# A change to a kernel

A Trainium2 kernel in Tile for eight cores. Each change is traced through the code before it is run; then its result is given, and at the end why.

## The inputs

From the reference program:

~~~python
kernel_name = 'mk_xattn_ffn_d2_seqx_r4_aa91db'
~~~

The reference program's inputs, by name, type and shape, before any split over the cores:

~~~text
x: bfloat16 [4, 512, 256]
ctx_1024: bfloat16 [4, 1024, 256]
L0_xattn_cos: bfloat16 [1024, 32]
L0_xattn_sin: bfloat16 [1024, 32]
L0_xattn_ln_lat_g: bfloat16 [256]
L0_xattn_ln_lat_b: bfloat16 [256]
L0_xattn_ln_ctx_g: bfloat16 [256]
L0_xattn_ln_ctx_b: bfloat16 [256]
L0_xattn_Wq: bfloat16 [256, 1024]
L0_xattn_Wkv: bfloat16 [256, 2048]
L0_xattn_Wo: bfloat16 [1024, 256]
L0_xattn_bo: bfloat16 [256]
L0_ffn_router_w: bfloat16 [8, 256]
L0_ffn_router_b: bfloat16 [8]
L0_ffn_expert_w: bfloat16 [8, 256, 256]
L0_ffn_expert_b: bfloat16 [8, 256]
L1_xattn_Wq: bfloat16 [256, 16, 64]
L1_xattn_bq: bfloat16 [16, 64]
L1_xattn_Wk: bfloat16 [256, 16, 64]
L1_xattn_bk: bfloat16 [16, 64]
L1_xattn_Wv: bfloat16 [256, 16, 64]
L1_xattn_bv: bfloat16 [16, 64]
L1_xattn_Wo: bfloat16 [16, 64, 256]
L1_xattn_bo: bfloat16 [256]
L1_ffn_Wq: bfloat16 [256, 512]
L1_ffn_Wk: bfloat16 [256, 512]
L1_ffn_Ws: bfloat16 [256, 40]
L1_ffn_Wd: bfloat16 [256, 40]
L1_ffn_Wv: bfloat16 [5, 256, 64]
L1_ffn_Wo: bfloat16 [5, 64, 256]
~~~

## The kernel

This version passes the check below. Parts that the changes do not touch are left out, as marked.

~~~python
import concourse.bass as bass
import concourse.tile as tile
from concourse import mybir
from concourse import replica_groups as RG
from concourse.masks import make_identity
BF = mybir.dt.bfloat16
F32 = mybir.dt.float32
U32 = mybir.dt.uint32
AF = mybir.ActivationFunctionType
ALU = mybir.AluOpType
AX = mybir.AxisListType
POOL = mybir.EngineType.Pool
EPS = 1e-5
CLIP_LO = 1.670170079024566e-05
CLIP_HI = 59874.14171519782
SAFE_LO, SAFE_HI = 1e-30, 1e25
def input_shard_spec():
    return {
        "x": (("core_a", "core_b"), "hbm", None),
        "ctx_1024": (("core_a", "core_b"), "hbm", None),
        "L0_xattn_cos": ("hbm", None),
        "L0_xattn_sin": ("hbm", None),
    }
def _route(arm, to_rank):
    node = getattr(arm, "node_id_4", 0)
    base = arm.logical - arm.logical % 8
    s = RG.logical_to_physical_core_id(arm.logical, node)
    d = RG.logical_to_physical_core_id(base + to_rank, node)
    a = RG.CoreAddress.from_physical(d)
    return dict(pid=a.pnc, routing_id=a.rid, dma_engine_mask=RG.get_dma_mask_from_physical(s, d))
def _engines(rank_from, rank_to):
    s = RG.logical_to_physical_core_id(rank_from, 0)
    d = RG.logical_to_physical_core_id(rank_to, 0)
    return bin(RG.get_dma_mask_from_physical(s, d)).count("1")
def kernel(tc, ins, outs):
    nc = tc.nc
    ins = {k: v[:] for k, v in ins.items()}
    PE, ACT, DVE, PL, SP = nc.tensor, nc.scalar, nc.vector, nc.gpsimd, nc.sync
# ... lines 39 to 41 left out
    with contextlib.ExitStack() as es:
        W = es.enter_context(tc.sbuf_pool(name="w", bufs=1))
        R = es.enter_context(tc.sbuf_pool(name="r", bufs=3))
        ps = es.enter_context(tc.psum_pool(name="ps", bufs=2))
        es.enter_context(tc.manual_schedule())
        def wt(name, shape, dt=BF, tag=None):
            return W.tile(shape, dt, name=name, tag=tag or name, bufs=1)
        def pm(name, tag):
            return ps.tile([128, 512], F32, name=name, tag=tag, bufs=1)
        def pmb(name, tag):
            return ps.tile([128, 1024], BF, name=name, tag=tag, bufs=1)
        vec = wt("vec", [32, 128])
        vrow, flat, r0 = {}, {}, 0
        for nm in ("L0_xattn_ln_ctx_g", "L0_xattn_ln_ctx_b", "L0_xattn_ln_lat_g", "L0_xattn_ln_lat_b", "L1_xattn_bq", "L1_xattn_bk", "L1_xattn_bv"):
# ... lines 56 to 59 left out
        vecl = wt("vecl", [24, 128])
        def vload(eng, nm):
            n = flat[nm].shape[0]
            if vrow[nm] < 8:
                eng.dma_start(out=vec[vrow[nm]:vrow[nm] + n, :], in_=flat[nm])
            else:
                eng.dma_start(out=vecl[vrow[nm] - 8:vrow[nm] - 8 + n, :], in_=flat[nm])
# ... lines 67 to 76 left out
        for nm in ("L0_xattn_ln_ctx_g", "L0_xattn_ln_ctx_b", "L0_xattn_ln_lat_g", "L0_xattn_ln_lat_b"):
# ... lines 78 to 85 left out
        def load_w(name, src, cols):
            t = wt(name, [128, 2, cols])
            SP.dma_start(out=t[:], in_=src.rearrange("(k p) f -> p k f", p=128))
            return t
# ... lines 90 to 97 left out
        for nm in ("L1_xattn_bk", "L1_xattn_bq", "L1_xattn_bv"):
# ... lines 99 to 109 left out
        wsd = wt("wsd", [128, 2, 80])
# ... lines 111 to 121 left out
        def late_weights():
            late["wq1"] = a = wt("wq1", [128, 2, 1024], tag="wq")
            SP.dma_start(out=a[:], in_=ins["L1_xattn_Wq"].rearrange("(k p) h f -> p k (h f)", p=128))
            late["wo1"] = b = wt("wo1", [128, 8, 256], tag="wks")
            SP.dma_start(out=b[:], in_=ins["L1_xattn_Wo"].rearrange("(n a) k f -> (a k) n f", a=2))
        gat = wt("gat", [128, 8, 2, 256])
        ident = wt("ident", [128, 128])
# ... lines 129 to 144 left out
        tri = wt("tri", [128, 5, 5])
        PL.memset(tri[:], 1.0)
        PL.affine_select(out=tri[:], in_=tri[:], compare_op=ALU.is_gt, fill=0.0, base=0, pattern=[[1, 5], [-1, 5]], channel_multiplier=0)
        def keep_warm(n, tag, bufs=1):
            if bufs == 1:
                wu = pm("wu", tag)[:]
            else:
                wu = ps.tile([128, 2, 512], F32, name="wu", tag=tag, bufs=bufs)[:, 0, :]
            for _ in range(n):
                PE.matmul(wu, wz[:, 0:128], wz[:], start=True, stop=True)
# ... lines 155 to 175 left out
        def send(dst, src):
            s = cc.sems[sem_no[0]]
            sem_no[0] += 1
            for arm in tc.SwitchCoreId([POOL], n=128):
                cc.remote_dma(dst[:], src[:], remote_sem=s, **_route(arm, (arm.logical % 8) ^ 1))
            pending.append((dst, s))
        def recv(dst):
            while any(d is dst for d, _ in pending):
                d, s = pending.popleft()
                cc.wait_inc(s, _engines(0, 1), acquire=[d[:]])
        def rsqrt(var, n, name, scale=1.0, eps=0):
            y = R.tile([128, n], F32, name=name + "y", tag=f"ny{n}")
            ACT.activation(out=y[:], in_=var, func=AF.Ln, scale=scale, bias=epsc[:, eps:eps + 1])
            ACT.activation(out=y[:], in_=y[:], func=AF.Exp, scale=-0.5)
            return y
        def stats(mv, src, n):
            for i in range(n):
                st = R.tile([128, 6], F32, name="st", tag="st", bufs=4)
                DVE.bn_stats(out=st[:], in_=src(i))
                DVE.bn_aggr(out=mv[:, i, :], in_=st[:])
        def ln_gen(src, name, res, lag=True):
            mv = R.tile([128, 1, 2], F32, name=name + "mv", tag="mv1")
            stats(mv, lambda i: src, 1)
            yield NEXT
            r = rsqrt(mv[:, :, 1], 1, name)
            if lag:
                yield NEXT
            xn = R.tile([128, 256], BF, name=name + "xn", tag="xn")
            DVE.tensor_scalar(out=xn[:], in0=src, scalar1=mv[:, 0, 0:1], scalar2=r[:, 0:1], op0=ALU.subtract, op1=ALU.mult)
            res.append(xn)
            yield 0
        def transpose2(xn, tag):
            p = pmb("pT", tag)
            for k in range(2):
                PE.transpose(p[:, k * 128:(k + 1) * 128], xn[:, k * 128:(k + 1) * 128], ident[:])
            return p
        def evac2(p):
            t = R.tile([128, 2, 128], BF, name="xnT", tag="xnT")
            DVE.tensor_copy(t[:], p[:, 0:256].rearrange("p (k t) -> p k t", k=2))
            return t
# ... lines 216 to 229 left out
        def vcol(nm, k):
            return vc[:, vrow[nm] + k:vrow[nm] + k + 1]
        wks = wt("wks", [128, 2, 1024], tag="wks")
        def swap_halves(hf, e0, e1):
            cols = slice(hf * 512, (hf + 1) * 512)
            for q, eng in ((0, e0), (1, e1)):
                for k in range(2):
                    o = wks[:, k, cols].rearrange("p (h t f) -> p h t f", t=2, f=32)[:, :, q, :]
                    i_ = wkv0[:, k, cols].rearrange("p (h t f) -> p h t f", t=2, f=32)[:, :, 1 - q, :]
                    eng(o, i_)
        lnx = []
        for i in range(2):
            lnx.append(R.tile([128, 256], BF, name="ln", tag="xn"))
# ... lines 243 to 245 left out
        pr = ps.tile([128, 2, 1024], BF, name="pr", tag="sc", bufs=2)
# ... lines 247 to 263 left out
        pl_ = ps.tile([128, 2, 1024], BF, name="pl", tag="sc", bufs=2)
# ... lines 265 to 272 left out
        def flush():
            while evq:
                evq.popleft()[1]()
        def nb():
            banks.append(banks.pop(0))
            t = banks[-1]
            while any(b == t for b, _ in evq):
                evq.popleft()[1]()
            return t
        def k0_task(pr_):
            t = []
            for i, w_ in enumerate((wkv0, wks)):
# ... lines 285 to 288 left out
                def ev(i=i, p_=p_):
                    t.append(R.tile([128, 512], BF, name=f"t{i}", bufs=2))
                    DVE.tensor_tensor(out=t[i][:], in0=p_[:], in1=ropeT[:, i, :], op=ALU.mult)
                    if i == 1:
                        (DVE if pr_ < 2 else PL).tensor_tensor(out=k0o[pr_ // 2][:, pr_ % 2, :], in0=t[0][:], in1=t[1][:], op=ALU.add)
                        if pr_ % 2 == 1:
                            send(k0r[pr_ // 2], k0o[pr_ // 2])
# ... lines 296 to 301 left out
        def q0_task(g):
            tag = nb()
            p = pm("pq0", tag)
            for j in range(2):
                pr_ = 2 * g + j
                for k in range(2):
                    PE.matmul(p[:, j * 256:(j + 1) * 256], wq0[:, k, pr_ * 128:(pr_ + 1) * 128], latT[:, k, :], start=(k == 0), stop=(k == 1))
            evq.append((tag, lambda: ACT.copy(q0[g][:], p[:].rearrange("p (j t) -> p j t", j=2))))
            yield 0.53
        def copier():
            return ACT.copy if side[0] == "A" else DVE.tensor_copy
        def v_task(dst, rem, lhs, w, off, hh, engs):
            for i in range(4):
                tag = nb()
                p = pm("pv_", tag)
                for k in range(2):
                    PE.matmul(p[:], lhs(k)[:, i * 128:(i + 1) * 128], w[:, k, off + hh * 512:off + (hh + 1) * 512], start=(k == 0), stop=(k == 1))
                def ev(i=i, p=p):
                    (engs or copier())(dst[hh][:, i, :, 0:64], p[:].rearrange("p (h f) -> p h f", f=64))
                    if i == 3:
                        send(rem[hh], dst[hh])
                evq.append((tag, ev))
                yield 0.53
        NEXT = "next slot"
        held = {}
        lanes = {"chain": deque(), "bulk": deque()}
        tasks = {}
        class Task:
            def __init__(self, name, gen, lane):
                self.gen, self.lane, self.done, self.name, self.flushed = gen, lane, False, name, False
                tasks[name] = self
                lanes[lane].append(self)
        def step(lane):
            q = lanes[lane]
            while q:
                try:
                    c = next(q[0].gen)
                    held[lane] = c == NEXT
                    return c
                except StopIteration:
                    q[0].done = True
                    q.popleft()
            return None
        def is_done(nm):
            if nm[0] == "k":
                return nm[1] in qready if isinstance(nm, tuple) else tasks[nm].done
            if isinstance(nm, tuple):
                return tasks[f"chain1_{nm[1]}"].done
            return tasks[nm].done
        def ensure(names):
            for nm in names:
                if isinstance(nm, tuple):
                    for _ in range(200):
                        if is_done(nm):
                            break
                        step("chain")
                    assert is_done(nm), nm
            names = [nm for nm in names if not isinstance(nm, tuple)]
            names = [nm for nm in names if not tasks[nm].flushed]
            for nm in names:
                t = tasks[nm]
                n = 0
                while not t.done:
                    step(t.lane)
                    n += 1
                    assert n < 200, nm
            if any(tasks[nm].lane == "bulk" for nm in names):
                flush()
                for t in tasks.values():
                    t.flushed = t.done
        class Slot:
            def __init__(self, scores, cols, clip, pv, post, needs, needs_pv, rv=()):
                self.scores, self.cols, self.clip, self.pv, self.post = scores, cols, clip, pv, post
                self.needs, self.needs_pv, self.rv = needs, needs_pv, rv
                self.s = self.P = self.post2 = None
        def emit_scores(sl):
            ensure(sl.needs)
            sl.s = ps.tile([128, 2, 512], F32, name="s", tag="sc", bufs=2)
            sl.scores(sl.s)
        def emit_exp(sl):
            sl.P = R.tile([128, 2, 512], BF, name="P", tag="P", bufs=4)
            n = sl.cols
            ACT.activation(out=sl.P[:, :, 0:n], in_=sl.s[:, :, 0:n], func=AF.Exp, scale=0.125)
        def emit_clip(sl):
            if sl.clip:
                DVE.tensor_scalar(out=sl.P[:], in0=sl.P[:], scalar1=CLIP_LO, scalar2=CLIP_HI, op0=ALU.max, op1=ALU.min)
        def chain_step():
            if held.get("chain"):
                held["chain"] = False
            else:
                step("chain")
        def pipeline(slots, events, rate, stop):
            N = stop
            def at(n, f):
                if 0 <= n < N:
                    f(slots[n])
            def pv(sl):
                ensure(sl.needs_pv)
                sl.pv(sl.P)
            def post(sl):
                if sl.post:
                    sl.post()
            emit_scores(slots[0])
            emit_scores(slots[1])
            for m in range(0, N, 2):
                for n in (m, m + 1):
# ... lines 408 to 411 left out
                flush()
                for t in tasks.values():
                    t.flushed = t.done
                at(m - 2, pv)
                chain_step()
# ... lines 417 to 423 left out
                for _ in range(k - k // 2):
                    step("bulk")
                chain_step()
                at(m, emit_clip)
                at(m + 1, emit_clip)
                emit_scores(slots[m + 2])
                emit_scores(slots[m + 3])
                for _ in range(k // 2):
                    step("bulk")
                chain_step()
        on = [[wt(f"on{L}_{t}", [128, 16, 64]) for t in range(2)] for L in range(2)]
        normed = set()
        rcs = [[wt(f"rcs{L}_{t}", [128, 16 if L < 2 else 8], F32) for t in range(2)] for L in range(3)]
        def check_sums(rc, n):
            ok = R.tile([128, 16], F32, name="ok", bufs=1)[:, 0:n]
            DVE.tensor_scalar(out=ok, in0=rc, scalar1=SAFE_LO, scalar2=None, op0=ALU.is_ge)
            DVE.scalar_tensor_tensor(out=ok, in0=rc, scalar=SAFE_HI, in1=ok, op0=ALU.is_le, op1=ALU.mult)
            okr = R.tile([128, 1], BF, name="okr", bufs=2)
            DVE.tensor_reduce(out=okr[:], in_=ok, axis=AX.X, op=ALU.min)
            return okr
        def count_ok(okr, tag):
            p = pm("pok", tag)
            PE.matmul(p[0:1, 0:1], okr[:], onec[:], start=True, stop=True)
            return p
        def flag_bad(p):
            flag = R.tile([1, 1], I32, name="flag", bufs=2)
            DVE.tensor_scalar(out=flag[:], in0=p[0:1, 0:1], scalar1=127.5, scalar2=None, op0=ALU.is_lt)
            return flag
        def load_flag(flag):
            return nc.values_load(flag[:], min_val=0, max_val=1)
        def safe_head(q, ks, vs, dst, tags, tagT):
            nb_ = len(ks)
            sc_ = [pm(f"ss{i}", tags[i]) for i in range(nb_)]
            mx = R.tile([128, 2], F32, name="smx", bufs=1)
            for i in range(nb_):
                w = 512 // len(ks[i])
                for c, k in enumerate(ks[i]):
                    PE.matmul(sc_[i][:, c * w:(c + 1) * w], q, k, start=True, stop=True)
                DVE.tensor_reduce(out=mx[:, i:i + 1], in_=sc_[i][:], axis=AX.X, op=ALU.max)
            if nb_ == 2:
                DVE.tensor_reduce(out=mx[:, 0:1], in_=mx[:], axis=AX.X, op=ALU.max)
            DVE.tensor_scalar(out=mx[:, 0:1], in0=mx[:, 0:1], scalar1=-0.125, scalar2=None, op0=ALU.mult)
            P = wt("sP", [128, 2, 512], tag="v0o0")
            for i in range(nb_):
                ACT.activation(out=P[:, i, :], in_=sc_[i][:], func=AF.Exp, scale=0.125, bias=mx[:, 0:1])
            pT = pmb("spT", tagT)
            for b in range(4 * nb_):
                PE.transpose(pT[:, b * 128:(b + 1) * 128], P[:, b // 4, (b % 4) * 128:(b % 4 + 1) * 128], ident[:])
            PT = wt("sPT", [128, 1024], tag="v0o1")
            DVE.tensor_copy(PT[:, 0:512 * nb_], pT[:, 0:512 * nb_])
            o = pm("so", tags[0])
            for b in range(4 * nb_):
                PE.matmul(o[:, 0:65], PT[:, b * 128:(b + 1) * 128], vs[b], start=(b == 0), stop=(b == 4 * nb_ - 1))
            DVE.reciprocal(out=mx[:, 1:2], in_=o[:, 64:65])
            DVE.tensor_scalar(out=dst, in0=o[:, 0:64], scalar1=mx[:, 1:2], scalar2=None, op0=ALU.mult)
        def padded_q():
            qz = wt("qz", [128, 2, 128], tag="cn")
            DVE.memset(qz[:], 0.0)
            return qz
        def pad_q(qz, q, j):
            for h in range(2):
                rows = slice(64 * h, 64 * h + 64)
                DVE.tensor_copy(qz[rows, h, :], q[rows, bass.ds(j, 1), :].rearrange("p a t -> p (a t)"))
        def safe1(t, xo):
# ... lines 488 to 497 left out
            oT = R.tile([128, 8, 128], BF, name="oT", tag="oT", bufs=1)
# ... lines 499 to 504 left out
        def attn_slots(L, order, q, ko, kr, vo, vr, kneed, vneed):
# ... lines 506 to 510 left out
            for pair, t, g in order:
                def scores(s, pair=pair, t=t, g=g):
                    kt = (kr if g else ko)[pair // 2]
                    if g:
                        recv(kt)
                    for i in range(4):
                        for h in range(2):
                            rows = slice(64 * h, 64 * h + 64)
                            PE.matmul(s[:, h, i * 128:(i + 1) * 128], kt[rows, pair % 2, i * 128:(i + 1) * 128], q(pair, t)[rows], start=True, stop=True)
                def pv(P, pair=pair, t=t, g=g):
                    key = (pair // 2, t)
                    first = key not in banks
                    if first:
                        banks[key] = ps.tile([128, 4, 65], F32, name="o", tag="o", bufs=1)
                    o = banks[key]
                    vt = (vr if g else vo)[pair // 4]
                    if g:
                        recv(vt)
                    left[key] -= 1
                    for i in range(4):
                        for h in range(2):
                            PE.matmul(o[:, 2 * (pair % 2) + h, :], P[:, h, i * 128:(i + 1) * 128], vt[:, i, (pair % 4) * 2 + h, :], start=first and i == 0 and h == 0, stop=(g == 1 and i == 3), skip_group_check=True)
                def post(pair=pair, t=t):
                    key = (pair // 2, t)
                    if left[key] or (L, t, pair // 2) in normed:
                        return
                    normed.add((L, t, pair // 2))
                    o = banks[key]
                    rc = rcs[L][t][:, 4 * (pair // 2):4 * (pair // 2) + 4]
                    DVE.reciprocal(out=rc, in_=o[:, :, 64])
                    DVE.tensor_tensor(out=on[L][t][:, 4 * (pair // 2):4 * (pair // 2) + 4, :], in0=o[:, :, 0:64], in1=rc.unsqueeze(2).to_broadcast([128, 4, 64]), op=ALU.mult)
# ... lines 542 to 562 left out
        def oproj(L, t, wo, bias, resid, tagT, tagO, res):
            oT = R.tile([128, 8, 128], BF, name="oT", tag="oT", bufs=1)
            po = None
            for g in range(4):
                while (L, t, g) not in normed:
                    yield 0.0
                if L == 1 and g == 3:
                    okr = check_sums(rcs[1][t][:], 16)
                p = pmb("oTp", tagT)
                for j in range(2):
                    pr_ = 2 * g + j
                    PE.transpose(p[:, j * 128:(j + 1) * 128], on[L][t][:, 2 * pr_:2 * pr_ + 2, :].rearrange("p h f -> p (h f)"), ident[:])
                if L == 1 and g == 3:
                    cnt = count_ok(okr, "m2")
                yield 0.14
                DVE.tensor_copy(oT[:, 2 * g:2 * g + 2, :], p[:, 0:256].rearrange("p (k t) -> p k t", k=2))
                if tagO != tagT or g == 3:
                    if L == 1 and g == 3:
                        flag = flag_bad(cnt)
                    if po is None:
                        po = pm("po", tagO)
                        PE.matmul(po[:, 0:256], ones[:], bias()[:], start=True, stop=False)
                    for k in (range(2 * g, 2 * g + 2) if tagO != tagT else range(8)):
                        PE.matmul(po[:, 0:256], oT[:, k, :], wo()[:, k, :], start=False, stop=(k == 7))
                    yield 0.3 if tagO != tagT else NEXT
            xo = R.tile([128, 256], F32, name="xo", tag="xres", bufs=4)
            DVE.tensor_tensor(out=xo[:], in0=po[:, 0:256], in1=resid(), op=ALU.add)
            res.append(xo)
            if L == 1:
                bad = load_flag(flag)
                with tc.If(bad != 0, preferred_fallthrough_block=False):
                    safe1(t, xo)
        x1, x2, x3 = [[], []], [[], []], [[], []]
        def moe(t):
# ... lines 597 to 609 left out
            lg = R.tile([128, 8], F32, name="lg")
            DVE.tensor_copy(lg[:], pl[:, 0:8])
            mx = R.tile([128, 8], F32, name="mx")
            DVE.max(out=mx[:], in_=lg[:])
            nm_ = R.tile([128, 1], F32, name="nm")
            DVE.tensor_scalar(out=nm_[:], in0=mx[:, 0:1], scalar1=-1.0, scalar2=None, op0=ALU.mult)
            ix = R.tile([128, 8], U32, name="ix")
            DVE.max_index(out=ix[:], in_max=mx[:], in_values=lg[:])
            ixf = R.tile([128, 1], F32, name="ixf")
            DVE.tensor_copy(ixf[:], ix[:, 0:1])
            yield NEXT
            ex = R.tile([128, 8], F32, name="ex")
            sm = R.tile([128, 1], F32, name="sm")
# ... lines 623 to 625 left out
            cwb = R.tile([128, 8], BF, name="cwb")
# ... lines 627 to 630 left out
            cwT = R.tile([8, 128], BF, name="cwT")
# ... lines 632 to 652 left out
            x2_ = R.tile([128, 256], F32, name=nm + "x2", tag="xres", bufs=4)
# ... lines 654 to 674 left out
            def ev():
                if side[0] == "A":
                    ACT.activation(out=k1o[pr_ // 2][:, pr_ % 2, :], in_=p[:], func=AF.Identity, bias=vcol("L1_xattn_bk", pr_))
                else:
                    DVE.tensor_scalar(out=k1o[pr_ // 2][:, pr_ % 2, :], in0=p[:], scalar1=vcol("L1_xattn_bk", pr_), scalar2=None, op0=ALU.add)
                if pr_ % 2 == 1:
                    send(k1r[pr_ // 2], k1o[pr_ // 2])
# ... lines 682 to 705 left out
        def chain0(t):
            yield from oproj(0, t, lambda: wo0, lambda: bo0, lambda: xin[:, t, :], "m0", "m1", x1[t])
            yield from moe(t)
            yield from q1_gen(t)
        bo1v = wt("bo1v", [1, 256])
        def bias1_task():
            bvb = wt("bvb", [128, 8])
            DVE.tensor_copy(bvb[:], vc[:, vrow["L1_xattn_bv"]:vrow["L1_xattn_bv"] + 8])
            tag = nb()
            p = pm("pbo", tag)
            for k in range(8):
                PE.matmul(p[0:1, 0:256], bvb[:, k:k + 1], late["wo1"][:, k, :], start=(k == 0), stop=(k == 7))
            evq.append((tag, lambda: DVE.tensor_tensor(out=bo1v[:], in0=p[0:1, 0:256], in1=bo1[:], op=ALU.add)))
            yield 1.05
        qf = {}
        qready = set()
        dgs = {}
        def dgt(t):
            big = wt(f"dg{t}", [128, 6, 5, 128], tag="AB"[t])
            sm_ = [wt(f"dg{t}_{i}", [128, 5, 128], tag=f"k0o{2 * t + i}") for i in range(2)]
            dgs[t] = lambda h: big[:, h] if h < 6 else sm_[h - 6][:]
            return dgs[t]
        mo = [wt(f"mo{t}", [128, 8, 5], F32) for t in range(2)]
        def top2(l, out, name, eng):
            n = l.shape[1]
            G, E = (R.tile([128, 16, 5, 5], BF, name=name + c, tag="G", bufs=2)[:, 0:n] for c in "GE")
            other = l.unsqueeze(2).to_broadcast([128, n, 5, 5])
            me = l.unsqueeze(3).to_broadcast([128, n, 5, 5])
            DVE.tensor_tensor(out=G, in0=other, in1=me, op=ALU.is_gt)
            DVE.tensor_tensor(out=E, in0=other, in1=me, op=ALU.is_equal)
            eng.tensor_tensor(out=E, in0=E, in1=tri[:].unsqueeze(1).to_broadcast([128, n, 5, 5]), op=ALU.mult)
            eng.tensor_tensor(out=G, in0=G, in1=E, op=ALU.add)
            rk = R.tile([128, n, 5], F32, name=name + "rk", tag=f"rk{n}", bufs=1)
            if eng is DVE:
                DVE.reduce_sum(out=rk[:], in_=G, axis=AX.X)
            else:
                eng.tensor_tensor(out=rk[:], in0=G[:, :, :, 0], in1=G[:, :, :, 1], op=ALU.add)
                for i in range(2, 5):
                    eng.tensor_tensor(out=rk[:], in0=rk[:], in1=G[:, :, :, i], op=ALU.add)
                for _ in range(4):
                    yield 0
            DVE.tensor_scalar(out=out, in0=rk[:], scalar1=1.5, scalar2=None, op0=ALU.is_lt)
        def ffn_gen(t, tb):
            nm = f"f{t}"
            xr = []
            yield from ln_gen(x3[t][0][:], nm, xr, t == 0)
            p = transpose2(xr[0], "m0")
            if t == 0:
                yield 0
            xT = evac2(p)
            if t == 0:
                yield 0
            pk = pm(nm + "pk", "m1")
            for j in range(4):
                for k in range(2):
                    PE.matmul(pk[:, j * 128:(j + 1) * 128], wkf[:, k, j * 128:(j + 1) * 128], xT[:, k, :], start=(k == 0), stop=(k == 1))
            pg = pm(nm + "pg", "m0")
            for k in range(2):
                PE.matmul(pg[:, 0:80], xT[:, k, :], wsd[:, k, :], start=(k == 0), stop=(k == 1))
            pq = pm(nm + "pq", "m2")
            for j in range(4):
                for k in range(2):
                    PE.matmul(pq[:, j * 128:(j + 1) * 128], wqf[:, k, j * 128:(j + 1) * 128], xT[:, k, :], start=(k == 0), stop=(k == 1))
            px = pg[:, 128:448]
            for k in range(2):
                PE.matmul(px, xT[:, k, :], wvf[:, k].rearrange("p e f -> p (e f)"), start=(k == 0), stop=(k == 1))
            if t == 0:
                yield NEXT
            ACT.copy(kfo[t][:], pk[:].rearrange("p (j t) -> p j t", j=4))
            send(kfr[t], kfo[t])
            gl = R.tile([128, 2, 8, 5], F32, name="gl")
            DVE.tensor_copy(gl[:], pg[:, 0:80].rearrange("p (a h e) -> p a h e", a=2, e=5))
            qf[t] = wt(f"qf{t}", [128, 4, 128], tag=f"q0_{t}")
            DVE.tensor_copy(qf[t][:], pq[:].rearrange("p (j t) -> p j t", j=4))
            qready.add(t)
            sg = R.tile([128, 8, 5], F32, name="sg")
            ACT.activation(out=sg[:], in_=gl[:, 0], func=AF.Exp, scale=-1.0)
            xv = R.tile([128, 5, 64], BF, name="xv", bufs=2)
            ACT.copy(xv[:], px.rearrange("p (e f) -> p e f", e=5))
            yield 0
            mv_ = R.tile([128, 8, 5], F32, name="mv_")
            ge = PL if t == 0 else DVE
            if t == 0:
                both = R.tile([128, 16, 5], F32, name="both", bufs=1)
                yield from top2(gl[:].rearrange("p a h e -> p (a h) e"), both[:], nm + "vo", ge)
                DVE.tensor_copy(mv_[:], both[:, 0:8])
                DVE.tensor_copy(mo[t][:], both[:, 8:16])
            else:
                yield from top2(gl[:, 0], mv_[:], nm + "v", ge)
            DVE.tensor_scalar(out=sg[:], in0=sg[:], scalar1=1.0, scalar2=None, op0=ALU.add)
            DVE.reciprocal(out=sg[:], in_=sg[:])
            wv = R.tile([128, 8, 5], BF, name="wv")
            ge.tensor_tensor(out=wv[:], in0=sg[:], in1=mv_[:], op=ALU.mult)
            yield 0
            tmp = R.tile([128, 5, 8, 64], BF, name="tmpv", bufs=1)
            for e in (4, 3, 0, 1, 2):
                (PL if e >= 3 else DVE).tensor_tensor(out=tmp[:, e], in0=xv[:, e, :].unsqueeze(1).to_broadcast([128, 8, 64]), in1=wv[:, :, e].unsqueeze(2).to_broadcast([128, 8, 64]), op=ALU.mult)
                if t == 0 and e < 3:
                    yield 0
            if t == 1:
                yield from top2(gl[:, 1], mo[t][:], nm + "o", ge)
            else:
                yield 0
            dg = dgt(t)
            def diag(eng, h):
                if eng is PL:
                    PL.tensor_tensor(out=dg(h), in0=ident[:].unsqueeze(1).to_broadcast([128, 5, 128]), in1=mo[t][:, h, :].unsqueeze(2).to_broadcast([128, 5, 128]), op=ALU.mult)
                else:
                    for e in range(5):
                        eng.tensor_scalar(out=dg(h)[:, e, :], in0=ident[:], scalar1=mo[t][:, h, e:e + 1], scalar2=None, op0=ALU.mult)
            if t == 1:
                diag(PL, 2)
            yield 0
            pvv = pm(nm + "pvv", "m0")
            for e in range(5):
                PE.matmul(pvv[:], ident[:], tmp[:, e].rearrange("p h f -> p (h f)"), start=(e == 0), stop=(e == 4))
            if t == 0:
                yield NEXT
            DVE.tensor_copy(vfo[t][:, :, 0:64], pvv[:].rearrange("p (h f) -> p h f", f=64))
            send(vfr[t], vfo[t])
            if t == 0:
                for h in range(8):
                    diag(PL, h)
            else:
                diag(PL, 3)
                for h in (0, 1, 6):
                    diag(DVE, h)
                yield 0
                for h in (4, 5):
                    diag(PL, h)
        def late_diag():
            for h in (7,):
                for e in range(5):
                    ACT.mul(dgs[1](h)[:, e, :], ident[:], mo[1][:, h, e:e + 1])
        def chain1(t, tagO, tb):
            yield from oproj(1, t, lambda: late["wo1"], lambda: bo1v, lambda: x2[t][0][:], "m0", "m1", x3[t])
            yield from ffn_gen(t, tb)
        fbank = {}
        def ffn_slot(units):
            def scores(s):
                for u, (pair, t, kh) in enumerate(units):
                    recv(kfr[kh])
                    for i, kt in enumerate((kfo[kh], kfr[kh])):
                        for h in range(2):
                            rows = slice(64 * h, 64 * h + 64)
                            c = (2 * u + i) * 128
                            PE.matmul(s[:, h, c:c + 128], kt[rows, pair, :], qf[t][rows, pair, :], start=True, stop=True)
            def bank(pair, t):
                key = t if pair < 3 else 2
                return key, (2 * pair if pair < 3 else 2 * t)
            def pv(P):
                for u, (pair, t, kh) in enumerate(units):
                    key, c = bank(pair, t)
                    first = key not in fbank
                    if first:
                        fbank[key] = ps.tile([128, 6, 65], F32, name=f"fo{key}", tag=("o", "m2", "m1")[key], bufs=1)
                    o = fbank[key]
                    recv(vfr[kh])
                    for i, vt in enumerate((vfo[kh], vfr[kh])):
                        for h in range(2):
                            b = (2 * u + i) * 128
                            PE.matmul(o[:, c + h, :], P[:, h, b:b + 128], vt[:, 2 * pair + h, :], start=first and i == 0 and h == 0, stop=(kh == 1 and i == 1), skip_group_check=True)
            need = [("k", kh) for _, _, kh in units] + [("k", t) for _, t, _ in units]
            return Slot(scores, 256 * len(units), False, pv, None, need, [("v", kh) for _, _, kh in units])
        def ffn_norm(t):
            for key, c, h0, n in ((t, 0, 0, 6), (2, 2 * t, 6, 2)):
                o = fbank[key]
                rc = rcs[2][t][:, h0:h0 + n]
                DVE.reciprocal(out=rc, in_=o[:, c:c + n, 64])
                DVE.tensor_tensor(out=nf[t][:, h0:h0 + n, :], in0=o[:, c:c + n, 0:64], in1=rc.unsqueeze(2).to_broadcast([128, n, 64]), op=ALU.mult)
        nf = [wt(f"nf{t}", [128, 8, 64]) for t in range(2)]
        zrow = wt("zrow", [1, 384])
        PL.memset(zrow[:], 0.0)
        yout = wt("yout", [128, 2, 256])
        def mixed(t, tag):
            p = pm(f"pcT{t}", tag)
            PE.matmul(p[:, 0:384], zrow[:, 0:128], zrow[:, 0:384], start=True, stop=False, skip_group_check=True)
            return p
        def mix(p, t, heads):
            for h in heads:
                w, d = nf[t][:, h, :], dgs[t](h)
                last = h == heads[-1]
                PE.matmul(p[0:64, 0:256], w, d[:, 0:2, :].rearrange("p e t -> p (e t)"), start=False, stop=last, skip_group_check=True)
                PE.matmul(p[64:128, 0:256], w, d[:, 2:4, :].rearrange("p e t -> p (e t)"), start=False, stop=last, skip_group_check=True)
                PE.matmul(p[0:64, 256:384], w, d[:, 4, :], start=False, stop=last, skip_group_check=True)
        def safe_ffn(t):
            qz = padded_q()
            with tc.For_i(0, 4, 1) as j:
                pad_q(qz, qf[t], j)
                for h in range(2):
                    ks = [[kt[kh][:, bass.ds(j, 1), :].rearrange("p a s -> p (a s)") for kh in range(2) for kt in (kfo, kfr)]]
                    vs = [vt[kh][:, bass.ds(2 * j + h, 1), :].rearrange("p a f -> p (a f)") for kh in range(2) for vt in (vfo, vfr)]
                    safe_head(qz[:, h, :], ks, vs, nf[t][:, bass.ds(2 * j + h, 1), :].rearrange("p a f -> p (a f)"), ("o",), "m0")
            p = mixed(t, "m0")
            mix(p, t, range(8))
            project(t, p, "o")
        def project(t, p, tag):
            cT = R.tile([128, 3, 128], BF, name="cT")
            ACT.copy(cT[:, 0:2, :], p[:, 0:256].rearrange("p (b t) -> p b t", b=2))
            DVE.tensor_copy(cT[0:64, 2, :], p[0:64, 256:384])
            po = pm("pfo", tag)
            for b in range(3):
                n = 128 if b < 2 else 64
                PE.matmul(po[:, 0:256], cT[0:n, b, :], wof[0:n, b, :], start=(b == 0), stop=(b == 2))
            DVE.tensor_tensor(out=yout[:, t, :], in0=po[:, 0:256], in1=x3[t][0][:], op=ALU.add)
        def ffn_out(t):
            s = cc.sems[16 + t]
            for arm in tc.SwitchCoreId([POOL], n=128):
                cc.remote_dma(gat[:, arm.logical % 8, t, :], yout[:, t, :], remote_sem=s, **_route(arm, 0))
        def out_store(t):
            total = sum(_engines(r, 0) for r in range(8))
            for arm in tc.SwitchCoreId([POOL], n=128):
                if arm.logical % 8 == 0:
                    cc.wait_inc(cc.sems[16 + t], total, acquire=[gat[:, :, t, :]])
            SP.dma_start(out=outs[0].rearrange("b (h p n) f -> p (b h) n f", h=2, n=2)[:, :, t, :], in_=gat[:, :, t, :])
# ... lines 921 to 923 left out
        for _ in q0_task(0):
# ... lines 925 to 927 left out
        def v0_task(hh, engs):
            return v_task(v0o, v0r, lambda k: ctxnTk[k], wkv0, 1024, hh, engs)
        def v1_task(hh, engs):
            return v_task(v1o, v1r, lambda k: ctxT["t"][:, k, :], wv1, 0, hh, engs)
        def late_task():
            late_weights()
            yield 0
        def set_banks(l):
            banks[:] = l
        set_banks(["m0", "m1", "m2"])
        for nm, g in [("v0_0", v0_task(0, None)), ("k0_2", k0_task(2)), ("k0_3", k0_task(3)), ("q0_1", q0_task(1)),
                      ("k0_4", k0_task(4)), ("q0_2", q0_task(2)), ("k0_5", k0_task(5)), ("v0_1", v0_task(1, ACT.copy)),
                      ("k0_6", k0_task(6)), ("k0_7", k0_task(7)), ("q0_3", q0_task(3)), ("late", late_task()),
                      ("moew", moe_w_task()), ("ctxT", ctxT_task())]:
# ... lines 942 to 951 left out
        slots = attn_slots(0, order0, lambda p, t: q0[p // 2][:, p % 2, t * 128:(t + 1) * 128], k0o, k0r, v0o, v0r,
                           lambda p, t: [f"k0_{p | 1}", f"q0_{p // 2}"], lambda p: [f"v0_{p // 4}"])
# ... lines 954 to 958 left out
        def at_L0B():
            set_banks(["m2"])
            Task("chain0_0", chain0(0), "chain")
            for nm, g in [("k1_0", k1_task(0)), ("k1_1", k1_task(1)), ("v1_0", v1_task(0, None)), ("k1_2", k1_task(2)), ("k1_3", k1_task(3)),
                          ("k1_4", k1_task(4)), ("k1_5", k1_task(5)), ("v1_1", v1_task(1, None)), ("k1_6", k1_task(6)), ("k1_7", k1_task(7)),
                          ("bias1", bias1_task())]:
                Task(nm, g, "bulk")
        def at_L1A():
            Task("chain0_1", chain0(1), "chain")
        def at_L1B():
            Task("chain1_0", chain1(0, "m0", "m0"), "chain")
            Task("chain1_1", chain1(1, "m1", "m1"), "chain")
        events = {14: [lambda: ensure(["k0_7", "late"]), at_L0B], 20: [at_L1A], 40: [at_L1B]}
        pipeline(slots, events, lambda n: 18 if n == 0 else 4 if n < 14 else 2, 62)
        def ex(n):
            emit_exp(slots[n])
        def sco(n):
            emit_scores(slots[n])
        def pv(n):
            ensure(slots[n].needs_pv)
            slots[n].pv(slots[n].P)
            if slots[n].post:
                slots[n].post()
        def chain():
            step("chain")
        ensure(["chain1_0"])
        ex(62)
        pv(60)
        chain()
        pv(61)
        chain()
        ex(63)
        pv(62)
        sco(64)
        ex(64)
        pv(63)
        chain()
        sco(65)
        ex(65)
        chain()
        pv(64)
        chain()
        chain()
        keep_warm(2, "m2")
        chain()
        sco(66)
        ex(66)
        pv(65)
        sco(67)
        ex(67)
        pv(66)
        chain()
        chain()
        sco(68)
        ex(68)
        sco(69)
        ex(69)
        chain()
        sco(70)
        ex(70)
        sco(71)
        ex(71)
        late_diag()
        keep_warm(4, "m0")
        pv(67)
        chain()
        pv(68)
        ffn_norm(0)
        for n in (69, 70, 71):
            pv(n)
        ffn_norm(1)
        okr = [check_sums(rcs[2][t][:], 8) for t in range(2)]
        p0 = mixed(0, "m0")
        mix(p0, 0, range(8))
        cnt = count_ok(okr[0], "o")
        flag = flag_bad(cnt)
        project(0, p0, "o")
        p1 = mixed(1, "m2")
        mix(p1, 1, (0, 1, 6, 2, 3, 4, 5, 7))
        bad = load_flag(flag)
        with tc.If(bad != 0, preferred_fallthrough_block=True):
            safe_ffn(0)
        ffn_out(0)
        cnt = count_ok(okr[1], "o")
        flag = flag_bad(cnt)
        project(1, p1, "m1")
        bad = load_flag(flag)
        with tc.If(bad != 0, preferred_fallthrough_block=True):
            safe_ffn(1)
        ffn_out(1)
        out_store(0)
        out_store(1)
~~~

## The check

Each version is built for the chip and then run in the instruction-level simulator with its race detector on. The run must end, and the outputs must be finite and agree with the reference within bounds. A version can fail by a data race, a semaphore race, a deadlock, NaN or inf, wrong values, a read of memory that it has not written, or a refusal by the build. The simulator fills memory that was never written with NaN and refuses most reads of bytes that still belong to an earlier tile. Tile gives a tile its slot at its first write; tiles of one tag take their slots in the order in which the code first writes them, while other ready work may be reordered; a deadlock over slots is found when the kernel is built.

## Change 1, to the kernel above

~~~diff
--- before.py
+++ after.py
@@ -379,7 +379,10 @@
             sl.s = ps.tile([128, 2, 512], F32, name="s", tag="sc", bufs=2)
             sl.scores(sl.s)
         def emit_exp(sl):
-            sl.P = R.tile([128, 2, 512], BF, name="P", tag="P", bufs=4)
+            if sl is slots[-1]:
+                sl.P = wt("Plast", [128, 2, 512], tag="wq")
+            else:
+                sl.P = R.tile([128, 2, 512], BF, name="P", tag="P", bufs=4)
             n = sl.cols
             ACT.activation(out=sl.P[:, :, 0:n], in_=sl.s[:, :, 0:n], func=AF.Exp, scale=0.125)
         def emit_clip(sl):
@@ -433,7 +436,7 @@
                 chain_step()
         on = [[wt(f"on{L}_{t}", [128, 16, 64]) for t in range(2)] for L in range(2)]
         normed = set()
-        rcs = [[wt(f"rcs{L}_{t}", [128, 16 if L < 2 else 8], F32) for t in range(2)] for L in range(3)]
+        rcs = [[wt(f"rcs{L}_{t}", [128, 16], F32) for t in range(2)] for L in range(2)]
         def check_sums(rc, n):
             ok = R.tile([128, 16], F32, name="ok", bufs=1)[:, 0:n]
             DVE.tensor_scalar(out=ok, in0=rc, scalar1=SAFE_LO, scalar2=None, op0=ALU.is_ge)
@@ -726,24 +729,17 @@
             dgs[t] = lambda h: big[:, h] if h < 6 else sm_[h - 6][:]
             return dgs[t]
         mo = [wt(f"mo{t}", [128, 8, 5], F32) for t in range(2)]
-        def top2(l, out, name, eng):
+        def top2(l, out, name):
             n = l.shape[1]
             G, E = (R.tile([128, 16, 5, 5], BF, name=name + c, tag="G", bufs=2)[:, 0:n] for c in "GE")
             other = l.unsqueeze(2).to_broadcast([128, n, 5, 5])
             me = l.unsqueeze(3).to_broadcast([128, n, 5, 5])
             DVE.tensor_tensor(out=G, in0=other, in1=me, op=ALU.is_gt)
             DVE.tensor_tensor(out=E, in0=other, in1=me, op=ALU.is_equal)
-            eng.tensor_tensor(out=E, in0=E, in1=tri[:].unsqueeze(1).to_broadcast([128, n, 5, 5]), op=ALU.mult)
-            eng.tensor_tensor(out=G, in0=G, in1=E, op=ALU.add)
+            DVE.tensor_tensor(out=E, in0=E, in1=tri[:].unsqueeze(1).to_broadcast([128, n, 5, 5]), op=ALU.mult)
+            DVE.tensor_tensor(out=G, in0=G, in1=E, op=ALU.add)
             rk = R.tile([128, n, 5], F32, name=name + "rk", tag=f"rk{n}", bufs=1)
-            if eng is DVE:
-                DVE.reduce_sum(out=rk[:], in_=G, axis=AX.X)
-            else:
-                eng.tensor_tensor(out=rk[:], in0=G[:, :, :, 0], in1=G[:, :, :, 1], op=ALU.add)
-                for i in range(2, 5):
-                    eng.tensor_tensor(out=rk[:], in0=rk[:], in1=G[:, :, :, i], op=ALU.add)
-                for _ in range(4):
-                    yield 0
+            DVE.reduce_sum(out=rk[:], in_=G, axis=AX.X)
             DVE.tensor_scalar(out=out, in0=rk[:], scalar1=1.5, scalar2=None, op0=ALU.is_lt)
         def ffn_gen(t, tb):
             nm = f"f{t}"
@@ -759,13 +755,13 @@
             for j in range(4):
                 for k in range(2):
                     PE.matmul(pk[:, j * 128:(j + 1) * 128], wkf[:, k, j * 128:(j + 1) * 128], xT[:, k, :], start=(k == 0), stop=(k == 1))
-            pg = pm(nm + "pg", "m0")
-            for k in range(2):
-                PE.matmul(pg[:, 0:80], xT[:, k, :], wsd[:, k, :], start=(k == 0), stop=(k == 1))
             pq = pm(nm + "pq", "m2")
             for j in range(4):
                 for k in range(2):
                     PE.matmul(pq[:, j * 128:(j + 1) * 128], wqf[:, k, j * 128:(j + 1) * 128], xT[:, k, :], start=(k == 0), stop=(k == 1))
+            pg = pm(nm + "pg", "m0")
+            for k in range(2):
+                PE.matmul(pg[:, 0:80], xT[:, k, :], wsd[:, k, :], start=(k == 0), stop=(k == 1))
             px = pg[:, 128:448]
             for k in range(2):
                 PE.matmul(px, xT[:, k, :], wvf[:, k].rearrange("p e f -> p (e f)"), start=(k == 0), stop=(k == 1))
@@ -773,49 +769,29 @@
                 yield NEXT
             ACT.copy(kfo[t][:], pk[:].rearrange("p (j t) -> p j t", j=4))
             send(kfr[t], kfo[t])
-            gl = R.tile([128, 2, 8, 5], F32, name="gl")
-            DVE.tensor_copy(gl[:], pg[:, 0:80].rearrange("p (a h e) -> p a h e", a=2, e=5))
             qf[t] = wt(f"qf{t}", [128, 4, 128], tag=f"q0_{t}")
             DVE.tensor_copy(qf[t][:], pq[:].rearrange("p (j t) -> p j t", j=4))
             qready.add(t)
+            gl = R.tile([128, 2, 8, 5], F32, name="gl")
+            DVE.tensor_copy(gl[:], pg[:, 0:80].rearrange("p (a h e) -> p a h e", a=2, e=5))
             sg = R.tile([128, 8, 5], F32, name="sg")
             ACT.activation(out=sg[:], in_=gl[:, 0], func=AF.Exp, scale=-1.0)
             xv = R.tile([128, 5, 64], BF, name="xv", bufs=2)
             ACT.copy(xv[:], px.rearrange("p (e f) -> p e f", e=5))
             yield 0
             mv_ = R.tile([128, 8, 5], F32, name="mv_")
-            ge = PL if t == 0 else DVE
-            if t == 0:
-                both = R.tile([128, 16, 5], F32, name="both", bufs=1)
-                yield from top2(gl[:].rearrange("p a h e -> p (a h) e"), both[:], nm + "vo", ge)
-                DVE.tensor_copy(mv_[:], both[:, 0:8])
-                DVE.tensor_copy(mo[t][:], both[:, 8:16])
-            else:
-                yield from top2(gl[:, 0], mv_[:], nm + "v", ge)
+            top2(gl[:, 0], mv_[:], nm + "v")
             DVE.tensor_scalar(out=sg[:], in0=sg[:], scalar1=1.0, scalar2=None, op0=ALU.add)
             DVE.reciprocal(out=sg[:], in_=sg[:])
             wv = R.tile([128, 8, 5], BF, name="wv")
-            ge.tensor_tensor(out=wv[:], in0=sg[:], in1=mv_[:], op=ALU.mult)
+            DVE.tensor_tensor(out=wv[:], in0=sg[:], in1=mv_[:], op=ALU.mult)
             yield 0
             tmp = R.tile([128, 5, 8, 64], BF, name="tmpv", bufs=1)
             for e in (4, 3, 0, 1, 2):
                 (PL if e >= 3 else DVE).tensor_tensor(out=tmp[:, e], in0=xv[:, e, :].unsqueeze(1).to_broadcast([128, 8, 64]), in1=wv[:, :, e].unsqueeze(2).to_broadcast([128, 8, 64]), op=ALU.mult)
-                if t == 0 and e < 3:
-                    yield 0
-            if t == 1:
-                yield from top2(gl[:, 1], mo[t][:], nm + "o", ge)
-            else:
-                yield 0
-            dg = dgt(t)
-            def diag(eng, h):
-                if eng is PL:
-                    PL.tensor_tensor(out=dg(h), in0=ident[:].unsqueeze(1).to_broadcast([128, 5, 128]), in1=mo[t][:, h, :].unsqueeze(2).to_broadcast([128, 5, 128]), op=ALU.mult)
-                else:
-                    for e in range(5):
-                        eng.tensor_scalar(out=dg(h)[:, e, :], in0=ident[:], scalar1=mo[t][:, h, e:e + 1], scalar2=None, op0=ALU.mult)
-            if t == 1:
-                diag(PL, 2)
-            yield 0
+            yield 0
+            if t == 0:
+                yield NEXT
             pvv = pm(nm + "pvv", "m0")
             for e in range(5):
                 PE.matmul(pvv[:], ident[:], tmp[:, e].rearrange("p h f -> p (h f)"), start=(e == 0), stop=(e == 4))
@@ -824,14 +800,24 @@
             DVE.tensor_copy(vfo[t][:, :, 0:64], pvv[:].rearrange("p (h f) -> p h f", f=64))
             send(vfr[t], vfo[t])
             if t == 0:
+                yield 0
+            top2(gl[:, 1], mo[t][:], nm + "o")
+            dg = dgt(t)
+            def diag(eng, h):
+                if eng is PL:
+                    PL.tensor_tensor(out=dg(h), in0=ident[:].unsqueeze(1).to_broadcast([128, 5, 128]), in1=mo[t][:, h, :].unsqueeze(2).to_broadcast([128, 5, 128]), op=ALU.mult)
+                else:
+                    for e in range(5):
+                        eng.tensor_scalar(out=dg(h)[:, e, :], in0=ident[:], scalar1=mo[t][:, h, e:e + 1], scalar2=None, op0=ALU.mult)
+            if t == 0:
                 for h in range(8):
                     diag(PL, h)
             else:
-                diag(PL, 3)
+                diag(PL, 2)
                 for h in (0, 1, 6):
                     diag(DVE, h)
                 yield 0
-                for h in (4, 5):
+                for h in (3, 4, 5):
                     diag(PL, h)
         def late_diag():
             for h in (7,):
@@ -841,6 +827,7 @@
             yield from oproj(1, t, lambda: late["wo1"], lambda: bo1v, lambda: x2[t][0][:], "m0", "m1", x3[t])
             yield from ffn_gen(t, tb)
         fbank = {}
+        rcf = wt("rcf", [128, 16], F32)
         def ffn_slot(units):
             def scores(s):
                 for u, (pair, t, kh) in enumerate(units):
@@ -870,7 +857,7 @@
         def ffn_norm(t):
             for key, c, h0, n in ((t, 0, 0, 6), (2, 2 * t, 6, 2)):
                 o = fbank[key]
-                rc = rcs[2][t][:, h0:h0 + n]
+                rc = rcf[:, 8 * t + h0:8 * t + h0 + n]
                 DVE.reciprocal(out=rc, in_=o[:, c:c + n, 64])
                 DVE.tensor_tensor(out=nf[t][:, h0:h0 + n, :], in0=o[:, c:c + n, 0:64], in1=rc.unsqueeze(2).to_broadcast([128, n, 64]), op=ALU.mult)
         nf = [wt(f"nf{t}", [128, 8, 64]) for t in range(2)]
@@ -879,8 +866,10 @@
         yout = wt("yout", [128, 2, 256])
         def mixed(t, tag):
             p = pm(f"pcT{t}", tag)
+            clear(p)
+            return p
+        def clear(p):
             PE.matmul(p[:, 0:384], zrow[:, 0:128], zrow[:, 0:384], start=True, stop=False, skip_group_check=True)
-            return p
         def mix(p, t, heads):
             for h in heads:
                 w, d = nf[t][:, h, :], dgs[t](h)
@@ -895,10 +884,7 @@
                 for h in range(2):
                     ks = [[kt[kh][:, bass.ds(j, 1), :].rearrange("p a s -> p (a s)") for kh in range(2) for kt in (kfo, kfr)]]
                     vs = [vt[kh][:, bass.ds(2 * j + h, 1), :].rearrange("p a f -> p (a f)") for kh in range(2) for vt in (vfo, vfr)]
-                    safe_head(qz[:, h, :], ks, vs, nf[t][:, bass.ds(2 * j + h, 1), :].rearrange("p a f -> p (a f)"), ("o",), "m0")
-            p = mixed(t, "m0")
-            mix(p, t, range(8))
-            project(t, p, "o")
+                    safe_head(qz[:, h, :], ks, vs, nf[t][:, bass.ds(2 * j + h, 1), :].rearrange("p a f -> p (a f)"), ("o",), "m1")
         def project(t, p, tag):
             cT = R.tile([128, 3, 128], BF, name="cT")
             ACT.copy(cT[:, 0:2, :], p[:, 0:256].rearrange("p (b t) -> p b t", b=2))
@@ -981,25 +967,28 @@
                 slots[n].post()
         def chain():
             step("chain")
+        def to_norm():
+            while step("chain") != 0.0 or not tasks["chain1_0"].done:
+                pass
         ensure(["chain1_0"])
         ex(62)
         pv(60)
-        chain()
+        to_norm()
         pv(61)
-        chain()
         ex(63)
         pv(62)
         sco(64)
         ex(64)
         pv(63)
+        keep_warm(2, "m2")
         chain()
         sco(65)
         ex(65)
         chain()
         pv(64)
         chain()
+        keep_warm(4, "m2")
         chain()
-        keep_warm(2, "m2")
         chain()
         sco(66)
         ex(66)
@@ -1008,11 +997,12 @@
         ex(67)
         pv(66)
         chain()
-        chain()
         sco(68)
         ex(68)
         sco(69)
         ex(69)
+        chain()
+        keep_warm(3, "m0")
         chain()
         sco(70)
         ex(70)
@@ -1027,24 +1017,21 @@
         for n in (69, 70, 71):
             pv(n)
         ffn_norm(1)
-        okr = [check_sums(rcs[2][t][:], 8) for t in range(2)]
+        okr = check_sums(rcf[:], 16)
         p0 = mixed(0, "m0")
         mix(p0, 0, range(8))
-        cnt = count_ok(okr[0], "o")
-        flag = flag_bad(cnt)
-        project(0, p0, "o")
-        p1 = mixed(1, "m2")
-        mix(p1, 1, (0, 1, 6, 2, 3, 4, 5, 7))
+        flag = flag_bad(count_ok(okr, "o"))
         bad = load_flag(flag)
         with tc.If(bad != 0, preferred_fallthrough_block=True):
             safe_ffn(0)
+            safe_ffn(1)
+            clear(p0)
+            mix(p0, 0, range(8))
+        p1 = mixed(1, "m2")
+        mix(p1, 1, (0, 1, 6, 2, 3, 4, 5, 7))
+        project(0, p0, "o")
         ffn_out(0)
-        cnt = count_ok(okr[1], "o")
-        flag = flag_bad(cnt)
         project(1, p1, "m1")
-        bad = load_flag(flag)
-        with tc.If(bad != 0, preferred_fallthrough_block=True):
-            safe_ffn(1)
         ffn_out(1)
         out_store(0)
         out_store(1)
~~~

### Trace

1. The hunks in order.
- `emit_exp`: `P` of `slots[-1]` becomes `Plast`, [128,2,512] BF, tag "wq" in pool `W`.
- `rcs`: the third pair goes. `rcf` [128,16] F32 replaces it in `ffn_norm` and `check_sums`.
- `top2`: no `eng`, no yields, all on DVE.
- `ffn_gen`: `pq` (m2) is now written before `pg` (m0). `gl` is copied after `qf`. "both" goes. Output-side `top2`, `dgt` and `diag` move behind `send(vfr[t], ...)`. Yields change.
- `mixed` is split into `mixed` and `clear`.
- `safe_ffn`: tagT becomes m1 and its own mix and project go.
- Driver: `to_norm`, moved `chain()` calls, `keep_warm` on m2 twice and on m0.
- Tail: one flag, one `If`, in which p0 (m0) is cleared and mixed again; p1 (m2) is mixed after it.

2. `Plast`. Its size is 2*512*2 = 2048 bytes; `wq1` under the same tag is 2*1024*2 = 4096, so it fits. Is `wq1` still to be read at `ex(71)`? By name its reader is `q1_gen` (body left out), which runs inside `chain0(t)`. Both chain0 tasks precede `chain1_0` in the chain lane, and `ensure(["chain1_0"])` comes before `ex(62)`. The new tile therefore takes its slot after the old tile's last printed use. With 2 units, `cols` is 512, so `sl.P[:, :, 0:n]` fills the whole tile before `pv(71)` reads it. The name `slots` is bound before `pipeline(...)` calls `emit_exp`. The other P tiles, 67 to 70, are now exactly four live ones for `bufs=4`.

3. `top2` as a plain function. Is some call still a `yield from`, or a generator that is never advanced? The new body has no `yield`, and the two calls, for `mv_` and `mo[t]`, are plain, so the instructions are emitted. `G` and `E` share two slots of tag "G". The next call's G and E wait for the previous pair's reads, all earlier on DVE. `rk8` has one slot, read by the `is_lt` line before reuse. No wait points forward.

4. PSUM in `ffn_gen`. m0 carries the transpose, then `pg`; `evac2` is emitted before `pg`. m2 carries `pq`, and `qf` evacuates it. `px = pg[:, 128:448]` starts with start=True in the bank of `pg[:, 0:80]`. That clears the bits but not the data of columns 0:80, whose group is finished, so the values stand (the Trainium skill's PSUM page says `first_mm` clears bits, not data). `gl` and `xv` are read before `pvv` takes m0 in code order.

5. `to_norm`. Can it spin for ever? It ends when `step` returns 0 or 0.0 while `chain1_0` is done, which `ensure` has established. `oproj(1, 1, ...)` yields 0.14 and 0.3, then 0.0 at a group not normed. `chain1_0` completes before slots 60 to 63 have had their `pv`, so these cannot complete a t=0 group. The group of slot 63 belongs to t=1 and cannot be normed after `pv(60)`. A yield of 0.0 is therefore reached. The order list is partly left out; the group of slot 63 being g=3 is the natural reading.

6. Chain steps after `pv(63)`, one by one.
- #1: `check_sums`, transposes, `cnt` in m2, yield 0.14. The preceding `keep_warm(2, "m2")` is complete in code and has no later reader.
- #2: `oT` copy, `flag_bad(cnt)`, `po`, yield 0.3.
- #3: `xo`, `load_flag`, `If`, then `stats`, NEXT.
- `keep_warm(4, "m2")`: does it land between `cnt` and its read? `flag_bad` was in #2, so no.
- #4: `rsqrt`, `xn`, yield 0.
- #5: transposes through `xv`, with `qready.add(1)`. `sco(66)` then finds ("k", 1).
- #6 after `pv(66)`: `top2` into `mv_`, `wv`.
- #7: `tmp`.
- `keep_warm(3, "m0")`: `pg` was read in #5, so m0 is free.
- #8: `pvv`, `vfo`, `send`, `top2` into `mo[1]`, `dgt(1)`, diag 2, 0, 1, 6.
- `late_diag`: diag 7 needs `dgs[1]` and `mo[1]`, both from #8.
- `keep_warm(4, "m0")`: the copy out of `pvv` is in #8.
- #9: diag 3, 4, 5, and the generator ends.
All eight heads 2, 0, 1, 6, 7, 3, 4, 5 are written once before `mix(p1, ...)`. For t=0 all eight come from `diag(PL, h)` before `chain1_0` ends.

7. `fbank` banks. Key 2 lives in m1. `pv(65)` comes after #5, by which point `pk` (m1) has been copied by `ACT.copy(kfo...)`. Key 1 lives in m2, and `pq` was evacuated in #5 before any t=1 slot's `pv`. The m2 warm tiles come earlier. No later chain step takes m1 or m2.

8. Sends. Order stays kfr[0], vfr[0], kfr[1], vfr[1], with one semaphore each. `recv` pops the same order. `pv(67)` calls `ensure` on chain1_1 first, so `vfr[1]` is pending by then. The number of sends is unchanged.

9. `rcf`. For t=0, columns 0:6 and 6:8; for t=1, 8:14 and 14:16. All 16 are written before `check_sums(rcf[:], 16)`; `ok` is 16 wide. No printed line still indexes `rcs[2]`.

10. The tail. p0 holds m0 across the `If`. `count_ok(okr, "o")` takes "o" after `ffn_norm(0)` has read `fbank[0]`. Does the `If` body need m0? `safe_head` uses "o" and now m1, and key 2 in m1 was read by `ffn_norm(1)`; m0 stays with p0. `sc_` in "o" is read by exp before `so` takes "o".

11. Is p0 correct when the branch runs? `clear(p0)` issues start=True over columns 0:384 on all 128 partitions, writing zeros and setting the bits. The eight heads then accumulate from the rewritten `nf[0]`. The Trainium skill's tensor page states that matmuls complete in program order, so the old sums cannot land late. p1 is mixed after the `If` from the possibly rewritten `nf[1]`, and m2 was freed by `ffn_norm(1)`. Both projections follow, with "o" and m1 free by then.

12. Weighing. No fault was met. The riskiest new accesses are `Plast` in the slot of `wq1`, closed by `ensure(["chain1_0"])` before `ex(62)`, and `late_diag` reading `mo[1]`, closed by #8 preceding it. What remains open is any use of tag "wq" in left-out lines and the exact slot order. The forecast is that the version passes.

Verdict before the run: it passes the check (chance of passing: 84 in 100).

### Result

The version passed the check.

## Why change 1 passed

A near version deadlocked:

~~~text
concourse.bass_interp.DeadlockException: Deadlock detected!
Tile pcT0_5154 (needed by I-5025, BassTileConditionalBlock from kernel.py::1023) is waiting for a slot of tag 'm0' of pool 'ps' (bufs=1); all of that tag's slots are held by pcT0_4981.
If the tiles on a line above must be live at the same time, raise bufs= for their tag or give some of them another tag.
Core 0, ins I-5181, InstMatmult from kernel.py::869 deadlocked waiting for instruction I-5025, BassTileConditionalBlock from kernel.py::1023 to start in instruction I-5181
[cut]
~~~

From that version to this one:

~~~diff
--- before.py
+++ after.py
@@ -867,6 +867,8 @@
         def mixed(t, tag):
             p = pm(f"pcT{t}", tag)
+            clear(p)
+            return p
+        def clear(p):
             PE.matmul(p[:, 0:384], zrow[:, 0:128], zrow[:, 0:384], start=True, stop=False, skip_group_check=True)
-            return p
         def mix(p, t, heads):
             for h in heads:
@@ -1024,6 +1026,6 @@
             safe_ffn(0)
             safe_ffn(1)
-            p = mixed(0, "m0")
-            mix(p, 0, range(8))
+            clear(p0)
+            mix(p0, 0, range(8))
         p1 = mixed(1, "m2")
         mix(p1, 1, (0, 1, 6, 2, 3, 4, 5, 7))
~~~

The place that could most easily break is the redo of head mixing inside the one `If`. `p0 = mixed(0, "m0")` is written before the branch and read after it by `project(0, p0, "o")`, and tag "m0" has `bufs=1`. Its slot therefore stays with p0 throughout the branch.

This version redoes the sum in that same tile: `clear(p0)` zeroes columns 0:384 and sets their bits with a start=True matmul, then `mix(p0, 0, range(8))` accumulates from the rewritten `nf[0]`. No new tile of "m0" is asked for, and `safe_head` takes "o" and "m1" for its scratch.

The near version had `p = mixed(0, "m0")` in the branch. Its message says that pcT0_5154, needed by the conditional block, waits for a slot of 'm0' whose only slot is held by pcT0_4981, the earlier `mixed(0, "m0")`. That holder is released only after its last reader, `project(0, p0, "o")`, which stands after the block. The block waits for the slot and the slot for a reader behind the block. The message states the slot rule and the code supplies the late reader; Tile found the cycle while building, so no program existed.

On a chip. No chip run of this version is shown, and a pass in the simulator leaves that open.

The trace in hindsight. The forecast was right. Step 10 decided it with "m0 stays with p0", and step 11 closed the values by `clear(p0)` and program order of the matmuls.

No step of the trace is shown to be false. In step 5, "`chain1_0` completes before slots 60 to 63 have had their `pv`" holds, since `ensure(["chain1_0"])` precedes `pv(60)`. "The group of slot 63 belongs to t=1" follows from it, provided that `left`, whose setup is left out, counts every slot of its key. That this group is g=3 rests on the left-out order list, as the step says, and the numbering of chain steps in step 6 rests on the same reading.

Step 2 rested on the left-out body of `q1_gen`; the pass settles that tag "wq" gave no slot fault, and that `to_norm` ends. Whether the branch was taken in the run is not shown.

To carry over. When a sum is redone inside a Tile `If` while its PSUM tile is read after the join, check that the branch rewrites that same tile, and that any new tile it takes under a one-slot tag has a holder whose last reader stands before the block, or one used only inside the block.
